# A change to a kernel

A Trainium2 kernel in raw Bass. Each change is traced through the code before it is run; then its result is given, and at the end why.

## The inputs

From the reference program:

~~~python
kernel_name = 'mk_decoder_preln_d1_seqx_r4_24f6f0'
~~~

The reference program's inputs, by name, type and shape:

~~~text
x: float32 [2, 1024, 256]
ctx_1024: float32 [2, 77, 256]
L0_attn_qkv_w: float32 [256, 768]
L0_attn_qkv_b: float32 [768]
L0_attn_out_w: float32 [256, 256]
L0_attn_out_b: float32 [256]
L0_attn_g_attn: float32 [256]
L0_attn_b_attn: float32 [256]
L0_attn_g1: float32 [256]
L0_attn_b1: float32 [256]
L0_attn_g2: float32 [256]
L0_attn_b2: float32 [256]
L0_attn_w_ctx: float32 [256, 256]
L0_attn_w_x: float32 [256, 256]
L0_attn_b_inl: float32 [256]
L0_attn_ff_w1: float32 [256, 1024]
L0_attn_ff_b1: float32 [1024]
L0_attn_ff_w2: float32 [1024, 256]
L0_attn_ff_b2: float32 [256]
L0_xattn_Wq: float32 [256, 256]
L0_xattn_bq: float32 [256]
L0_xattn_Wk: float32 [256, 256]
L0_xattn_bk: float32 [256]
L0_xattn_Wv: float32 [256, 256]
L0_xattn_bv: float32 [256]
L0_xattn_Wo: float32 [256, 256]
L0_xattn_bo: float32 [256]
L0_ffn_W_in: float32 [2040, 256]
L0_ffn_b_in: float32 [2040]
L0_ffn_W_out: float32 [256, 2040]
~~~

## The kernel

This version passes the check below. Parts that the changes do not touch are left out, as marked.

~~~python
from contextlib import ExitStack
import concourse.bass as bass
from concourse import mybir
F32 = mybir.dt.float32
F32R = mybir.dt.float32r
BF16 = mybir.dt.bfloat16
ALU = mybir.AluOpType
ACT = mybir.ActivationFunctionType
AX_X = mybir.AxisListType.X
P = 128
BATCH, SEQ, D = 2, 1024, 256
TOK = BATCH * SEQ
KT = D // P
CH = 512
NCH = TOK // CH
TPC = CH // P
HEADS, HD = 16, 16
CTX = 77
CTXP = 78
FF = 1024
FT = FF // P
# ... lines 22 to 28 left out
XQUADS = BATCH * KT * 2
XROWS = 3 * 2 * HD
CK = BATCH * CTXP
# ... lines 32 to 42 left out
QUADS = HT // 4
ITS = KT * BATCH
def layer(nc, a, out_t):
# ... lines 46 to 51 left out
    with ctx:
# ... lines 53 to 58 left out
        def sem(name):
            return ctx.enter_context(nc.semaphore(name))
# ... lines 61 to 76 left out
        stage = sb("stage", [P, QUADS, SEQ])
# ... lines 78 to 86 left out
        def v_(name, i=0, rows=P):
            at = VEC[name][0] + i
            return vec[0:rows, at:at + 1]
# ... lines 90 to 110 left out
        kbd = sb("kbd", [P, P // HD, KT * CK], F32R)
        wx4 = sb("wx4", [P, KT, 4 * D])
        sel = sb("sel", [P, 2 * P], BF16)
        xk2 = sb("xk2", [P, 2, KT, 4, CK], F32R)
        xvq = sb("xvq", [P, BATCH, KT * P // HD, 32])
        xsums = sb("xsums", [P, BATCH * KT, SEQ // HD])
        xrecip = sb("xrecip", [P, BATCH * KT, SEQ // HD])
# ... lines 118 to 124 left out
        xq2 = sb("xq2", [P, 3, 2, SEQ], F32R, s_xq2)
        s_xq2.close()
        early = sb("early", [P, 2, SEQ])
        ctx_t = early[:, 0, 0:KT * CK].rearrange("p (k n) -> p k n", k=KT)
        xk_hi = early[:, 0, KT * CK:2 * KT * CK].rearrange("p (k n) -> p k n", k=KT)
# ... lines 130 to 136 left out
        nrm_hi = sb("nrm_hi", [P, NCH, KT, CH])
# ... lines 138 to 143 left out
        xq_b[0] = sb("xq_b0", [P, 2, KT, SEQ], F32, s_late)
# ... lines 145 to 154 left out
        xq_b[1] = sb("xq_b1", [P, 2, KT, SEQ], F32, s_late)
        quot_b = [sb(f"quot_b{b}", [P, 2, KT, SEQ], F32, s_late) for b in range(BATCH)]
# ... lines 157 to 160 left out
        hid, hid_lo = with_low("hid", [P, FT, CH])
        hid_hi = sb("hid_hi", [P, FT, CH])
        wff, wff_lo = with_low("wff", [P, KT * FF + FT * D])
        wff_hi = sb("wff_hi", [P, KT * FF + FT * D])
        tree_hi = sb("tree_hi", [P, 2, KT, CH])
        xk_raw = stage[:].rearrange("p h n -> p (h n)")[:, 0:KT * 4 * CK]\
            .rearrange("p (m s n) -> p m s n", m=KT, s=4)
        x_in = [sem(f"x_in{c}") for c in range(NCH)]
        c_in, w_in3, w_out3, w_late, x0_in, out_st = [
            sem(n) for n in ("c_in", "w_in3", "w_out3", "w_late", "x0_in", "out_st")]
        passed = sem("passed")
        zeros_set, ones_set = sem("zeros_set"), sem("ones_set")
        wt_bias_in = sem("wt_bias_in")
        consts, wx01_ready = sem("consts"), sem("wx01_ready")
        class Norm:
            total, mean, d_ready, sq, sqs, var, sd, rs, bc = [
                sem(f"ln_{s}") for s in ("total", "mean", "d_ready", "sq", "sqs", "var", "sd", "rs", "bc")]
            def __init__(self, at, src, ready, per, d, bank, signals, gain=None, plus=0,
# ... lines 179 to 181 left out
                self.at = at * NCH
                self.out, self.scaled, self.hi = [sem(f"ln{at + 1}_{n}") if n in signals else None
                                                  for n in ("out", "scaled", "hi")]
            def square(self, c):
                return self.scratch[:, :, c % 2 * CH:(c % 2 + 1) * CH]
            def sum_of(self, what, c):
                return self.scratch[:, what, (2 + c % 2) * CH:(3 + c % 2) * CH]
        res1, res2, res4, res5 = sem("res1"), sem("res2"), sem("res4"), sem("res5")
# ... lines 190 to 192 left out
        ln4 = Norm(3, res, res4, 2, nrm, lambda c: 6 + c % 2, ("out",), plus=2)
        ln5 = Norm(4, res, res5, 2, nrm, lambda c: (7, 5, 3, 3)[c], ("out", "scaled", "hi"))
        rs2, r1sq, v2, sd2, xl_ready, b1_set = [
            sem(n) for n in ("rs2", "r1sq", "v2", "sd2", "xl_ready", "b1_set")]
        qk_ps, qk_hi, qk_free, v_ps, v_done = [sem(n) for n in ("qk_ps", "qk_hi", "qk_free", "v_ps", "v_done")]
        qk_st = [sem(f"qk_st{half}") for half in range(2)]
        xq_ps, xq_hi_s, xq_free, xk_ps, xk_hi_s, xk_free, xv_ps, xv_done = [
            sem(n) for n in ("xq_ps", "xq_hi_s", "xq_free", "xk_ps", "xk_hi_s", "xk_free", "xv_ps", "xv_done")]
        xk_in, xkeys = sem("xk_in"), sem("xkeys")
# ... lines 202 to 208 stand in the diff
            sem(n) for n in ("y_ready", "z_ps", "u_ready", "lag_ready", "c_ps", "c_ready", "z_set")]
        wff_in, wff_h, wff_l, ff1_ps, gelu, hid_h, hid_l, ff2_ps, x0_added = [sem(n) for n in (
            "wff_in", "wff_h", "wff_l", "ff1_ps", "gelu", "hid_h", "hid_l", "ff2_ps", "x0_added")]
        xattn_ready, xo_ps = sem("xattn_ready"), sem("xo_ps")
        lg_ps, silu_ready, dec_ready, cnt_ps, msk_ready, msk_h, msk_l, out_ps, tree_out, wt_h, wt_l = [
            sem(n) for n in ("lg_ps", "silu_ready", "dec_ready", "cnt_ps", "msk_ready", "msk_h", "msk_l", "out_ps",
                             "tree_out", "wt_h", "wt_l")]
        wt_in = [sem(f"wt_in{i}") for i in range(2)]
        class Attention:
            def __init__(self, name, steps, units, lead, causal, keys, width, scratch, bufs, recip_qd):
# ... lines 219 to 223 left out
                self.ld1, self.ld2, self.mrow, self.o_st, self.stage_free = [[sem(f"{name}_{s}{qd}") for qd in range(QUADS)]
                                                           for s in ("ld1", "ld2", "mrow", "o_st", "stage_free")]
                (self.s1_ps, self.s1_free, self.mx, self.mx_ps, self.neg, self.st_ps,
                 self.prob_ready, self.prob_masked, self.vq_ready, self.pv_ps, self.o_done,
                 self.sums_in, self.rec, self.rec_st, self.rec_free, self.den_in, self.num, self.num_last) = [
                    sem(f"{name}_{s}") if causal or s not in ("mx", "prob_masked") else None for s in (
# ... lines 230 to 233 left out
                self.late = {n: sem(f"{name}_{n}_late") for n in self.late_from}
# ... lines 235 to 259 left out
        self_steps = [(c, kt, max(0, (kt - TPC * c) * P), kt >= TPC * c, kt == 0, kt == TPC * (c + 1) - 1)
                      for c in range(SEQ // CH) for kt in range(TPC * (c + 1))]
        self_units = [(kt, i, kt * P, CH, i == kt) for i in range(SEQ // P) for kt in range(i + 1)]
        SA = Attention("sa", self_steps, self_units, 8, True, P, SEQ, (q3, k3, o3, r3),
                       (q1, k1, q2, k2, vq, prob, sums, recip, den, nrm), 0)
        def skewed(*stages, chunks=NCH):
            for step in range(chunks + max(lag for _, lag in stages)):
                for stage, lag in stages:
                    if 0 <= step - lag < chunks:
                        stage(step - lag)
        def cols_of(c):
            return slice(c * CH, (c + 1) * CH)
# ... lines 272 to 277 left out
        class Step:
            def __init__(self, g):
                self.g, self.chunk, self.tree, self.buf = g, g // TREES, g % TREES, g % 2
                self.at = slice(self.chunk * CH, (self.chunk + 1) * CH)
# ... lines 282 to 287 left out
        STEPS = TREES * NCH
        by_batch = [range(b * NCH // BATCH, (b + 1) * NCH // BATCH) for b in range(BATCH)]
        def qk_bank(c, m):
            return bank(5 + (4 * c + m) % 3 if c in by_batch[0] else m)
        UNITS = 2 * NCH
        def unit_at(u):
            return slice((u // 2) * CH, (u // 2 + 1) * CH)
# ... lines 295 to 304 left out
        def cross(n):
            return n // 4, n // 2 % 2, n % 2
# ... lines 307 to 310 left out
        def slot_of(n, i):
            if n == 0:
                return i if i < 8 else 9
            return 8 if (n, i) == (1, 0) else 9 * n + i
# ... lines 315 to 318 left out
        def q_loaded(n):
            return 16 * sum(q_parts(e) + 1 for e in range(n % 3, n + 1, 3))
# ... lines 321 to 348 left out
        def store_parts(sp, out3, part_hi, part_lo, m_of, half, at, done, r_lo):
            for r in range(3):
                part = part_lo if r == r_lo else part_hi
                sp.dma_start(out3[:, r, :, at], part[:, half, m_of, :]).then_inc(done, 16)
        def store_out(eng, A, it, qd):
            eng.wait_ge(A.o_done, 2 * (2 * it + qd) + 3)
            eng.sem_inc(passed, 1)
            eng.dma_start(A.o3[bass.ds(it, 1), 4 * qd:4 * qd + 4].rearrange("o h s d n -> (o h s d) n"),
                          stage[:, qd, :]).then_inc(A.o_st[qd], 16)
# ... lines 358 to 385 left out
        def _(sp):
# ... lines 387 to 398 left out
            def load_first(A, it, qd):
# ... lines 400 to 403 left out
                sp.dma_start(A.q1[0:4 * HD, qd, :].bitcast(F32),
                             A.q3[4 * qd:4 * qd + 4, 0, :, bass.ds(it * SEQ, SEQ)].rearrange("h d t -> d h t"))\
                    .then_inc(A.ld1[qd], 16)
                if A.causal:
                    for h in range(4):
                        sp.dma_start(A.k1[h:4 * HD:4, qd, h, :].bitcast(F32),
                                     k3[4 * qd + h, 0, :, bass.ds(it * SEQ, SEQ)]).then_inc(A.ld1[qd], 16)
            def load_second(A, it, qd):
# ... lines 412 to 415 left out
                at = bass.ds(it * SEQ, SEQ)
# ... lines 417 to 428 left out
            def attention(A, stored, per, store):
# ... lines 430 to 438 left out
                for half in range(2):
                    sp.wait_ge(stored[half], (NCH // 2 + 1) * per)
# ... lines 441 to 458 left out
            sp.wait_ge(attn_ready, NCH)
# ... lines 460 to 465 left out
            for r in range(3):
                for pair in range(4):
                    rows = slice(32 * pair, 32 * pair + 32)
                    sp.dma_start(xk_raw[32 * r:32 * r + 32, :, pair, :], (xk_lo if r == 1 else xk_hi)[rows])\
                        .then_inc(xk_in, 16)
            def load_q(n, at):
                b, m, qd = cross(n)
                for r in range(3):
                    for p in range(2):
                        rows = slice(64 * qd + 32 * p, 64 * qd + 32 * p + 32)
                        sp.dma_start(xq2[32 * r:32 * r + 32, n % 3, p, at].bitcast(F32),
                                     xq_b[b][rows, 1 if r == 2 else 0, m, at]).then_inc(xq2_in[n % 3], 16)
            def load_neg(n):
                sp.wait_ge(xmx_free, slot_of(n, 8) + 1)
                sp.dma_start(xq2[XROWS:XROWS + 2, n % 3, :, :].bitcast(F32), neg_max[:, n % 2, :].bitcast(F32))\
                    .then_inc(xq2_in[n % 3], 16)
            def load_tree(t):
                if t >= 2:
                    sp.wait_ge(wt_in[t % 2], 16 * (t // 2))
                sp.dma_start(raw_of(t), a["wt"][t]).then_inc(wt_in[t % 2], 16)
            sp.wait_ge(xkeys, 2)
            sp.wait_ge(xk_in, 16 * 12)
            for c in range(2):
# ... lines 489 to 513 stand in the diff
            sp.wait_ge(xo_ps, 2 * KT)
            for t in (6, 7):
                load_tree(t)
            for c in range(NCH):
                sp.wait_ge(tree_out, c + 2)
                sp.dma_start(out_t[:, :, c * CH:(c + 1) * CH], res[:, :, c * CH:(c + 1) * CH]).then_inc(out_st, 16)
            sp.wait_ge(out_st, 16 * NCH)
        @block.gpsimd
        def _(pool):
            def preset_keys(k1, k2, nth):
                pool.memset(k1[:].bitcast(F32), 0.0)
                pool.memset(k2[:].bitcast(F32), 0.0).then_inc(zeros_set, 1)
                pool.wait_ge(zeros_set, 3 * nth - 2)
                pool.memset(k2[2 * R2:2 * R2 + 2].bitcast(F32), 1.0).then_inc(ones_set, 1)
                pool.wait_ge(ones_set, 3 * nth - 2)
                for j in range(2):
                    row = k2[2 * R2:2 * R2 + 2, :, :, j, :].rearrange("r b p n -> r (b p) n")
                    pool.tensor_scalar(row, row.bitcast(F32), ident[2 * R2:2 * R2 + 2, 2 * R2 + j:2 * R2 + j + 1],
                                       None, ALU.mult).then_inc(ones_set, 1)
                pool.wait_ge(ones_set, 3 * nth)
            def preset_rest(q1, q2, vq, sums, nth, prob=None):
# ... lines 535 to 538 left out
                pool.memset(sums[:], 1.0).then_inc(zeros_set, 1)
                pool.wait_ge(zeros_set, 3 * nth - 1)
                pool.memset(q2[2 * R2:P].bitcast(F32), 0.0).then_inc(zeros_set, 1)
                pool.wait_ge(zeros_set, 3 * nth)
# ... lines 543 to 549 left out
            def attention(A, vals, ready):
                def copy_values(it, qd):
                    pool.wait_ge(A.pv_ps, 2 * (2 * it + qd) + 2)
                    src = vals[:, bass.ds(it, 1), :, 64 * qd:64 * qd + 64].rearrange("p o t (h d) -> p (o t) h d", h=4)
                    pool.tensor_copy(A.vq[0:A.keys, qd, :, :, 0:HD], src).then_inc(A.vq_ready, 1)
# ... lines 555 to 573 left out
            pool.wait_ge(attn_ready, NCH)
            pool.tensor_scalar(wx01[:], w3[:, :, 2 * D:3 * D], DT * DT, None, ALU.mult).then_inc(wx01_ready, 1)
            pool.memset(xvq[:], 1.0).then_inc(zeros_set, 1)
            pool.wait_ge(zeros_set, 4)
            pool.memset(xk_raw[XROWS:XROWS + 2], 1.0).then_inc(zeros_set, 1)
            pool.wait_ge(zeros_set, 5)
            pool.wait_ge(w_late, 16 * 4)
            pool.tensor_copy(sel[:], sel_f).then_inc(xkeys, 1)
            def split_weights(i):
                pool.wait_ge(wt_in[i % 2], 16 * (i // 2) + 16)
                pool.tensor_copy(rounded(hi_of(i)), raw_of(i)).then_inc(wt_h, 1)
                pool.wait_ge(wt_h, i + 1)
                pool.tensor_tensor(rounded(lo_of(i)), raw_of(i), hi_of(i), ALU.subtract).then_inc(wt_l, 1)
            pool.wait_ge(x0_in, 16)
            for c in range(NCH):
                pool.wait_ge(ln3.d_ready, 2 * (ln3.at + c) + 2)
# ... lines 590 to 618 stand in the diff
                pool.dma_start(xr3[i].rearrange("h (s n) -> (h s) n", s=HD), xrecip[:, i, :]).then_inc(xrec_st, 16)
                pool.wait_ge(xrec_st, 16 * i + 16)
# ... lines 621 to 633 stand in the diff
        def _(act):
            for t, n in ((vec[:], "vec"), (ident[:], "ident"), (caus_f[:], "causal"), (mean_w[:], "mean_w")):
                act.dma_start(t, a[n]).then_inc(c_in, 16)
            act.dma_start(vbias[:], a["vbias"]).then_inc(w_in3, 16)
            act.wait_ge(c_in, 64)
            def square(L):
                def chunk(c):
                    act.wait_ge(L.d_ready, 2 * (L.at + c) + 2)
                    if L.at + c >= 2:
                        act.wait_ge(L.sqs, L.at + c - 1)
                    act.activation(L.square(c), L.d[:, :, cols_of(c)], ACT.Square).then_inc(L.sq, 1)
                return chunk
            def deviation(L):
                def chunk(c):
                    act.wait_ge(L.var, L.at + c + 1)
                    if L.at + c >= 2:
                        act.wait_ge(L.rs, L.at + c - 1)
                    act.activation(sd[:, c % 2, 0, :], bank(L.bank(c), TPC), ACT.Sqrt, bias=v_("eps"))\
                        .then_inc(L.sd, 1)
                return chunk
            def second_deviation(c):
                act.wait_ge(v2, c + 1)
                act.activation(sd[:, c % 2, 1, :], sd[:, c % 2, 1, :], ACT.Sqrt, bias=v_("eps")).then_inc(sd2, 1)
            def first_bias(c):
                for k in range(KT):
                    act.wait_ge(ln1.scaled, 2 * c + k + 1)
                    act.activation(nrm[:, k, cols_of(c)], nrm[:, k, cols_of(c)], ACT.Identity, bias=v_("b_attn", k))\
                        .then_inc(ln1.out, 1)
            def qk_high(c):
                act.wait_ge(qk_st[c % 2], 16 * 12 * (c // 2) + 16 * 12)
                for m in range(4):
                    act.wait_ge(qk_ps, 4 * c + m + 1)
                    act.activation(part_hi[:, c % 2, m, :].bitcast(F32R), qk_bank(c, m), ACT.Identity,
                                   bias=v_("bqk", m)).then_inc(qk_hi, 1)
            for half in range(2):
                act.sem_inc(qk_st[half], 16 * 12)
            skewed((first_bias, 5), (second_deviation, 3), (deviation(ln1), 2), (square(ln1), 1))
            for c in range(NCH):
                qk_high(c)
            def attention(A):
# ... lines 674 to 691 left out
                def read_out(it, qd, c):
# ... lines 693 to 695 left out
                    act.activation(stage[:, qd, c * CH:(c + 1) * CH], bank(4), ACT.Copy).then_inc(A.o_done, 1)
# ... lines 697 to 701 left out
            for half in range(2):
                act.wait_ge(qk_st[half], 16 * 12 * (NCH // 2 + 1))
            attention(SA)
            def attention_out(c):
                for m in range(KT):
                    act.wait_ge(op_ps, 2 * c + m + 1)
                    act.activation(attn_o[:, m, cols_of(c)], bank(2 * (c % 2) + m), ACT.Identity, bias=v_("bo", m))\
# ... lines 709 to 715 left out
            def context_term(c):
                act.wait_ge(c_ps, 2 * c + 2)
                act.wait_ge(res1, c + 1)
                for m in range(KT):
                    act.activation(attn_o[:, m, cols_of(c)], bank(2 * c + m), ACT.Identity, bias=v_("binl", m))\
                        .then_inc(c_ready, 1)
            skewed((first_state, 5), (context_term, 6), (deviation(ln2), 3), (square(ln2), 2), (attention_out, 0))
            def drive(n, u):
                act.wait_ge(z_ps, UNITS * n + 2 * (u // 2) + 2)
                if n > 0:
                    act.wait_ge(lag_ready, UNITS * (n - 1) + u + 1)
                if n == 0:
                    act.activation(state(n + 1)[:, u % 2, unit_at(u)], bank(u), ACT.Tanh, bias=v_("binl", u % 2))\
# ... lines 729 to 731 left out
            def set_context(n, u):
                act.wait_ge(u_ready, UNITS * n + u + 1)
                act.activation(bank(u), attn_o[:, u % 2, unit_at(u)], ACT.Copy).then_inc(z_set, 1)
            for n in range(NITER):
                for c in range(NCH):
# ... lines 737 to 741 left out
                    if n == NITER - 1 and c == 2:
                        square(ln3)(0)
# ... lines 744 to 747 left out
            def third_high(c):
                for k in range(KT):
                    act.wait_ge(ln3.scaled, 2 * c + k + 1)
                    act.activation(rounded(nrm_hi[:, c, k, :]), nrm[:, k, cols_of(c)], ACT.Identity,
                                   bias=v_("b2", k)).then_inc(ln3.hi, 1)
            def context_keys():
                for m in range(KT):
                    act.wait_ge(xk_ps, m + 1)
                    act.activation(xk_hi[:, m, :].bitcast(F32R), bank(4 + m, BATCH * CTXP), ACT.Identity,
                                   bias=v_("xbk", m)).then_inc(xk_hi_s, 1)
            deviation(ln3)(0)
            square(ln3)(1)
            third_high(0)
            deviation(ln3)(1)
# ... lines 762 to 765 left out
            def xq_high(c, m):
                act.wait_ge(xq_ps, 2 * c + m + 1)
                act.wait_ge(x0_added, 2 * NCH)
                act.activation(rounded(xq_part(c, m, 0)), bank(xq_bank(c)), ACT.Identity, bias=v_("xbq", m))\
                    .then_inc(xq_hi_s, 1)
            for c in range(NCH):
                norm, nc = norm_beside(c)
                for m in range(FT + 1):
                    if m < FT:
                        act.wait_ge(ff1_ps, FT * c + m + 1)
                        if m == 0:
                            act.wait_ge(ff2_ps, c + 1)
                        act.activation(hid[:, m, :], bank(ff1_bank(m)), ACT.Gelu, bias=v_("ffb1", m)).then_inc(gelu, 1)
                    if m > 0:
                        act.wait_ge(gelu, FT * c + m + 4)
                        act.activation(rounded(hid_hi[:, m - 1, :]), hid[:, m - 1, :], ACT.Copy).then_inc(hid_h, 1)
                    if m == 3:
                        square(norm)(nc)
                    if m == 5 and c == 3:
                        xq_high(1, 0)
                deviation(norm)(nc)
# ... lines 787 to 791 left out
                if c == 0:
                    third_high(2)
                    square(ln3)(3)
                    deviation(ln3)(3)
                    third_high(3)
            def cross_exp(g):
                for p in range(2):
                    act.wait_ge(xst_ps, 2 * g + p + 1)
                    if g >= 2:
                        act.wait_ge(xpv_ps, g - 1)
                    act.activation(xprob[0:CTX, g % 2, p, :, :], psum[0:CTX, 2 * p:2 * p + 2, :], ACT.Exp, scale=SCALE)\
                        .then_inc(xprob_ready, 1)
            def cross_out(g):
# ... lines 805 to 811 stand in the diff
                cross_exp(g)
                if g > 0:
                    cross_out(g - 1)
                if g == 0:
                    xq_high(2, 1)
                if g == 1:
                    square(ln4)(3)
                if g == 2:
# ... lines 820 to 830 stand in the diff
                if c >= 2:
                    act.wait_ge(lg_ps, TREES * (c - 1))
                act.activation(rounded(tree_hi[:, c % 2]), nrm[:, :, cols_of(c)], ACT.Copy).then_inc(ln5.hi, 1)
            tree_high(0)
            tree_high(1)
            act.wait_ge(wt_bias_in, 16)
# ... lines 837 to 849 left out
            def last_norm(g):
                if g == 6:
                    square(ln5)(2)
                if g == 7:
                    deviation(ln5)(2)
                if g == 9:
                    tree_high(2)
                    square(ln5)(3)
                if g == 10:
                    deviation(ln5)(3)
# ... lines 860 to 863 left out
        def _(dve):
# ... lines 865 to 880 left out
            def total_squares(L):
                def chunk(c):
                    dve.wait_ge(L.sq, L.at + c + 1)
                    if L.at + c >= 2:
                        dve.wait_ge(L.var, L.at + c - 1)
                    dve.tensor_tensor(L.sum_of(1, c), L.square(c)[:, 0], L.square(c)[:, 1], ALU.add).then_inc(L.sqs, 1)
                return chunk
# ... lines 888 to 894 left out
            def scale(L):
                def chunk(c):
                    dve.wait_ge(L.bc, L.at + c + 1)
                    for k in range(KT):
                        at, r = nrm[:, k, cols_of(c)], bank(L.bank(c))
                        if L.gain:
                            dve.scalar_tensor_tensor(at, at, v_(L.gain, k), r, ALU.mult, ALU.mult).then_inc(L.scaled, 1)
                        else:
                            dve.tensor_tensor(at, at, r, ALU.mult).then_inc(L.out, 1)
                return chunk
            dve.wait_ge(c_in, 64)
            dve.tensor_scalar(b1_scaled[:], vec[:, VEC["b1"][0]:VEC["b1"][0] + KT], 1 / (DT * DT), None, ALU.mult)\
                .then_inc(b1_set, 1)
            def invert_first(c):
# ... lines 909 to 914 left out
                dve.tensor_tensor(r2, r, r, ALU.mult).then_inc(r1sq, 1)
                dve.wait_ge(r1sq, c + 1)
                dve.tensor_tensor(sd[:, c % 2, 1, :], r2, bank(ln1.bank(c), TPC), ALU.mult).then_inc(v2, 1)
# ... lines 918 to 920 left out
            def scale_twice(c):
                dve.wait_ge(ln1.bc, c + 1)
                for k in range(KT):
                    at = res[:, k, cols_of(c)]
                    dve.tensor_tensor(at, at, bank(ln1.bank(c)), ALU.mult).then_inc(rs2, 1)
                dve.wait_ge(rs2, 2 * c + 2)
                for k in range(KT):
                    dve.scalar_tensor_tensor(nrm[:, k, cols_of(c)], res[:, k, cols_of(c)], v_("g_attn", k), bank(4),
                                             ALU.mult, ALU.mult).then_inc(ln1.scaled, 1)
# ... lines 930 to 950 left out
            def attention(A, ready, beside=None):
# ... lines 952 to 977 left out
                def negate(it, qd):
# ... lines 979 to 981 left out
                    dve.tensor_scalar(neg_max[:, qd, :], psum[0:32, 7, 0:P], -1.0, None, ALU.mult).then_inc(A.neg, 1)
# ... lines 983 to 1016 left out
                def normalize(c):
# ... lines 1018 to 1030 left out
                    dve.tensor_tensor(num, num, den, ALU.mult).then_inc(ready, 1)
# ... lines 1032 to 1045 left out
            def add_state(c):
                for m in range(KT):
                    dve.wait_ge(y_ready, UNITS * NITER + 2 * c + m + 1)
                    at = res[:, m, cols_of(c)]
                    dve.scalar_tensor_tensor(at, nrm[:, m, cols_of(c)], DT * DT, at, ALU.mult, ALU.add).then_inc(res2, 1)
# ... lines 1051 to 1055 left out
            def advance(n, u):
                now, nxt = state(n)[:, u % 2, unit_at(u)], state(n + 1)[:, u % 2, unit_at(u)]
                dve.wait_ge(u_ready, UNITS * n + u + 1)
                if n == 0:
                    dve.scalar_tensor_tensor(nxt, now, 1 - DT * DT, nxt, ALU.mult, ALU.add).then_inc(y_ready, 1)
                else:
                    dve.wait_ge(lag_ready, UNITS * (n - 1) + u + 1)
                    dve.scalar_tensor_tensor(nxt, lag[:, u % 2, unit_at(u)], DT - 1, nxt, ALU.mult, ALU.add)\
                        .then_inc(y_ready, 1)
            def look_back(n, u):
                dve.wait_ge(y_ready, UNITS * (n + 1) + u + 1)
                dve.scalar_tensor_tensor(lag[:, u % 2, unit_at(u)], state(n + 1)[:, u % 2, unit_at(u)],
                                         -(2 - DT - DT * DT) / (1 - DT), state(n)[:, u % 2, unit_at(u)],
                                         ALU.mult, ALU.add).then_inc(lag_ready, 1)
# ... lines 1070 to 1073 left out
            def context_values():
                for m in range(KT):
                    dve.wait_ge(xk_hi_s, m + 1)
                    dve.scalar_tensor_tensor(xk_lo[:, m, :].bitcast(F32R), bank(4 + m, BATCH * CTXP), v_("xbk", m),
                                             xk_hi[:, m, :], ALU.add, ALU.subtract).then_inc(xk_free, 1)
                for b in range(BATCH):
                    dve.wait_ge(xv_ps, b + 1)
                    dve.wait_ge(zeros_set, 4)
                    dve.tensor_tensor(xvq[0:CTX, b, :, 0:HD], bank(6 + b, D)[0:CTX].rearrange("p (h d) -> p h d", d=HD),
                                      xvbias[0:CTX, :].rearrange("p (h d) -> p h d", d=HD), ALU.add).then_inc(xv_done, 1)
# ... lines 1084 to 1092 left out
            for c in range(NCH):
                if c == 2:
                    center(ln3)(0)
                if c == 3:
                    total_squares(ln3)(0)
# ... lines 1098 to 1105 left out
            total_squares(ln3)(1)
# ... lines 1107 to 1112 left out
            dve.sem_inc(res4, 2)
            def xq_low(c, m):
                dve.wait_ge(xq_hi_s, 2 * c + m + 1)
                dve.scalar_tensor_tensor(rounded(xq_part(c, m, 1)), bank(xq_bank(c)), v_("xbq", m),
                                         xq_part(c, m, 0), ALU.add, ALU.subtract).then_inc(xq_free, 1)
            def cross_max(n, i):
                at = slot_of(n, i)
                dve.wait_ge(xmx_ps, at + 1)
                dve.tensor_reduce(xrow_max[:, n % 2, :].rearrange("q (j p i) -> q p j i", j=2, p=2)[:, :, :, i],
                                  bank(slot_bank(at), 4 * CTXP).rearrange("q (p j k) -> q p j k", p=2, j=2),
                                  AX_X, ALU.max).then_inc(xmx_free, 1)
            def cross_neg(n):
                at = slot_of(n, 8)
                dve.wait_ge(xmx_ps, at + 1)
                if n >= 2:
                    dve.wait_ge(xq2_in[(n - 2) % 3], q_loaded(n - 2))
                dve.tensor_scalar(neg_max[:, n % 2, :], bank(slot_bank(at), P)[0:32], -1.0, None, ALU.mult)\
                    .then_inc(xmx_free, 1)
            for c in range(NCH):
# ... lines 1132 to 1137 left out
                for m in range(FT):
                    dve.wait_ge(hid_h, FT * c + m + 1)
# ... lines 1140 to 1143 left out
                    if m == 4:
                        total_squares(norm)(nc)
# ... lines 1146 to 1154 left out
                if c == 0:
                    center(ln3)(3)
                    third_low(2)
                    for stage in (total_squares, invert, scale):
                        stage(ln3)(3)
# ... lines 1160 to 1162 left out
                if c == 3:
                    for i in range(8):
                        cross_max(0, i)
                    cross_max(1, 0)
                    cross_neg(0)
                    for i in range(1, 8):
                        cross_max(1, i)
                dve.wait_ge(ff2_ps, c + 2)
                dve.wait_ge(x0_added, 2 * c + 2)
                for m in range(KT):
                    at = res[:, m, cols_of(c)]
                    dve.scalar_tensor_tensor(at, bank(4 + m), v_("ffb2", m), at, ALU.add, ALU.add).then_inc(res4, 1)
            def add_cross(c, m):
                dve.wait_ge(xo_ps, 2 * c + m + 1)
                at = res[:, m, cols_of(c)]
# ... lines 1178 to 1188 stand in the diff
                dve.wait_ge(ln5.hi, c + 1)
                at = cols_of(c)
                dve.tensor_tensor(rounded(nrm_lo[:, :, at]), nrm[:, :, at], tree_hi[:, c % 2], ALU.subtract)\
                    .then_inc(ln5.scaled, 1)
            cross_neg(1)
            total(ln4)(3)
            xq_low(2, 0)
            for g in range(2 * XQUADS):
                n, s = g // 2, g % 2
                if s == 0 and 2 <= n + 1 < XQUADS:
                    cross_neg(n + 1)
# ... lines 1200 to 1206 stand in the diff
                if g == 1:
                    center(ln4)(3)
                if g == 2:
                    total_squares(ln4)(3)
                if g == 3:
# ... lines 1212 to 1242 stand in the diff
                dve.wait_ge(lg_ps, st.g + 1)
                if st.g >= 2:
                    dve.wait_ge(cnt_ps, st.g - 1)
                dve.tensor_scalar(decide[:, st.buf, :], bank(logit_bank(st.g, 0)), wt_bias[:, st.tree, 0:1], 0.0,
                                  ALU.add, ALU.is_gt).then_inc(dec_ready, 1)
            def mask(st):
# ... lines 1249 to 1252 left out
                dve.scalar_tensor_tensor(masked[:, st.buf], psum[:, 4:6, :], 0.0, silu[:, st.buf],
                                         ALU.is_equal, ALU.mult).then_inc(msk_ready, 1)
# ... lines 1255 to 1262 left out
            def last_norm(g):
# ... lines 1264 to 1277 left out
                if g == 7:
                    total_squares(ln5)(2)
# ... lines 1280 to 1285 left out
                if g == 10:
                    total_squares(ln5)(3)
# ... lines 1288 to 1294 left out
        def _(pe):
# ... lines 1296 to 1301 left out
            def variance(L):
                def chunk(c):
                    pe.wait_ge(L.sqs, L.at + c + 1)
                    for t in range(TPC):
                        mm = pe.matmul(bank(L.bank(c))[:, t:t + 1], L.sum_of(1, c)[:, t * P:(t + 1) * P],
                                       mean_w[:, 0:1], start=True, stop=True)
                    mm.then_inc(L.var, 1)
                return chunk
# ... lines 1310 to 1342 left out
            def qk_beside(u):
# ... lines 1344 to 1347 left out
                if u == 33:
                    pe.wait_ge(qk_free, 3 + 4 * NCH)
# ... lines 1350 to 1442 left out
            pe.wait_ge(qk_free, 3 + 4 * NCH // BATCH)
            pe.wait_ge(consts, 1)
            attention(SA, qk_beside)
            def project(w, at, src, ready, per, done, bank_of, read):
                def chunk(c):
# ... lines 1448 to 1450 left out
                    for m in range(KT):
# ... lines 1452 to 1454 left out
                        mm.then_inc(done, 1)
                return chunk
            pe.wait_ge(w_out3, 48)
            def context_part(c):
# ... lines 1459 to 1462 left out
                for m in range(KT):
# ... lines 1464 to 1466 left out
                    mm.then_inc(c_ps, 1)
# ... lines 1468 to 1470 left out
            def xq_projection(c, m):
                pe.wait_ge(ln4.out, 2 * c + 2)
                pe.wait_ge(xq_free, 2 * c + m)
                for k in range(KT):
                    mm = pe.matmul(bank(xq_bank(c)), wx4[:, k, m * P:(m + 1) * P], nrm[:, k, cols_of(c)],
                                   start=k == 0, stop=k == 1)
                mm.then_inc(xq_ps, 1)
            def cross_unit(n, i):
                b, m, qd = cross(n)
                at = slot_of(n, i)
                pe.wait_ge(xkeys, 2)
                pe.wait_ge(xq_hi_s, 2 * (2 * b + i // 4) + m + 1)
                if at >= 2:
                    pe.wait_ge(xmx_free, at - 1)
                else:
                    pe.wait_ge(gelu, FT * NCH + 4)
                pe.matmul(bank(slot_bank(at), 4 * CTXP).rearrange("q (h k) -> q h k", h=4),
                          rounded(xq_b[b][:, 0, m, i * P:(i + 1) * P]),
                          kbd[:, 4 * qd:4 * qd + 4, m * CK + b * CTXP:m * CK + (b + 1) * CTXP],
                          start=True, stop=True).then_inc(xmx_ps, 1)
            def cross_turn(n):
                at = slot_of(n, 8)
                pe.wait_ge(xmx_free, max(at - 1, slot_of(n, 7) + 1))
                pe.transpose(bank(slot_bank(at), P)[0:32], xrow_max[:, n % 2, :], ident[:]).then_inc(xmx_ps, 1)
            def cross_scores(g, p):
# ... lines 1496 to 1504 left out
                mm.then_inc(xst_ps, 1)
            def cross_weigh(g):
# ... lines 1507 to 1509 left out
                if g > 0:
                    pe.wait_ge(xo_done, g)
# ... lines 1512 to 1523 left out
            def advance(n, c):
                pe.wait_ge(y_ready, UNITS * n + 2 * c + 2)
                if n == 0:
                    pe.wait_ge(c_ready, 2 * c + 2)
                else:
                    pe.wait_ge(z_set, UNITS * (n - 1) + 2 * c + 2)
# ... lines 1530 to 1534 left out
            for n in range(NITER):
                for c in range(NCH):
# ... lines 1537 to 1539 left out
            variance(ln3)(0)
            pe.wait_ge(w_late, 16 * 4)
            pe.wait_ge(u_ready, UNITS * NITER - 2)
# ... lines 1543 to 1548 left out
            variance(ln3)(1)
            pe.wait_ge(u_ready, UNITS * NITER)
# ... lines 1551 to 1556 left out
            def beside_last(k):
                if k in (2, 3):
                    for i in range(3 * k - 6, 3 * k - 3):
                        cross_unit(0, i)
                if k == 4:
                    cross_unit(0, 6)
                    cross_unit(0, 7)
                    cross_unit(1, 0)
                if k == 5:
                    cross_turn(0)
                if k in (5, 6, 7):
                    for i in {5: (1, 2), 6: (3, 4, 5), 7: (6, 7)}[k]:
                        cross_unit(1, i)
            pe.wait_ge(wff_l, NITER)
            for c in range(NCH):
                norm, nc = norm_beside(c)
                pe.wait_ge(ln3.out, 2 * c + 2)
                for m in range(FT):
                    pe.wait_ge(gelu, FT * c + m + 1)
                    if c == 0 and m == 3:
                        pe.wait_ge(ln3.scaled, 4)
                    for k in range(KT):
                        at = slice(k * FF + m * P, k * FF + (m + 1) * P)
                        mm = three(pe, bank(ff1_bank(m)), wff_hi[:, at], wff_lo[:, at], nrm_hi[:, c, k, :],
                                   nrm_lo[:, k, cols_of(c)], k == 0, k == KT - 1)
                    mm.then_inc(ff1_ps, 1)
                    if m == 3 and c == 3:
                        xq_projection(1, 0)
# ... lines 1585 to 1590 left out
                pe.wait_ge(res4, 2 * c + 2)
                for k in range(FT):
                    pe.wait_ge(hid_l, FT * c + k + 1)
                    for m in range(KT):
                        at = slice(KT * FF + k * D + m * P, KT * FF + k * D + (m + 1) * P)
                        mm = three(pe, bank(4 + m), wff_hi[:, at], wff_lo[:, at], hid_hi[:, k, :], hid_lo[:, k, :],
                                   k == 0, k == FT - 1)
                    if k == 0:
                        variance(norm)(nc)
                    if k == 1 and c == 3:
                        xq_projection(1, 1)
                    if k == 2:
                        spread_out(norm)(nc)
                    if c == 2 and k in (3, 5):
                        xq_projection(0, (k - 3) // 2)
                    if c == 3:
                        beside_last(k)
# ... lines 1608 to 1616 stand in the diff
                    pe.wait_ge(xq2_in[n % 3], q_loaded(n))
# ... lines 1618 to 1633 stand in the diff
                    pe.wait_ge(xq_free, 6)
                    mean(ln4)(3)
                if g == 2:
                    variance(ln4)(3)
                if g == 3:
# ... lines 1639 to 1662 stand in the diff
                if st.tree == 0:
                    pe.wait_ge(ln5.scaled, st.chunk + 1)
                if st.chunk == 0:
                    pe.wait_ge(wt_l, st.tree + 1)
                hi, lo = hi_of(st.tree), lo_of(st.tree)
                for half in range(2):
# ... lines 1669 to 1675 left out
            def counts(st):
                pe.wait_ge(dec_ready, st.g + 1)
                if st.g == 0:
                    pe.wait_ge(xo_done, 2 * XQUADS)
# ... lines 1680 to 1698 left out
            def last_norm(g):
# ... lines 1700 to 1707 left out
                if g == 6:
                    pe.wait_ge(res5, 2 * NCH)
                    mean(ln5)(2)
                if g == 7:
                    variance(ln5)(2)
# ... lines 1713 to 1717 left out
                if g == 10:
                    variance(ln5)(3)
# ... lines 1720 to 1788 left out
~~~

## The check

Each version is built for the chip and then run in the instruction-level simulator with its race detector on. The run must end, and the outputs must be finite and agree with the reference within bounds. A version can fail by a data race, a semaphore race, a deadlock, NaN or inf, wrong values, a read of memory that it has not written, or a refusal by the build. The simulator fills memory that was never written with NaN and refuses most reads of bytes that still belong to an earlier tile. The race detector takes semaphore waits and drains, with what follows from them, as order. Queue order serves between TensorE's matmuls and transposes, except in the row-tile case below; on another engine it does not order a compute instruction's write after an earlier compute instruction's read, whatever the distance. It also counts as data races, when nothing orders them, two engines on one PSUM bank and 32-partition quadrant, reads included; two matmuls from different row tiles of one tiling mode into one bank and quadrant; and two Pool instructions in which different Q7 cores both read or both write the same 16 partitions, the cores being counted from each operand's start partition. A wait on an engine's compute instruction covers its earlier compute instructions. Most reads of SBUF or PSUM bytes last written under another tensor's name are refused, padding included.

## Change 1, to the kernel above

~~~diff
--- before.py
+++ after.py
@@ -202,7 +202,7 @@
         xmx_ps, xmx_free, xst_ps, xprob_ready, xpv_ps, xo_done = [
             sem(n) for n in ("xmx_ps", "xmx_free", "xst_ps", "xprob_ready", "xpv_ps", "xo_done")]
         xq2_in = [sem(f"xq2_in{i}") for i in range(3)]
-        xpack_in = [sem(f"xpack_in{i}") for i in range(2)]
+        xnum_in, xsum_in = [sem(f"xnum_in{i}") for i in range(2)], sem("xsum_in")
         xrec, xrec_st, xden_in = sem("xrec"), sem("xrec_st"), sem("xden_in")
         attn_ready, op_ps, ctx_ready = sem("attn_ready"), sem("op_ps"), sem("ctx_ready")
         y_ready, z_ps, u_ready, lag_ready, c_ps, c_ready, z_set = [
@@ -489,25 +489,36 @@
                 sp.wait_ge(xq_free, 2 * c + 1)
                 for n in range(2):
                     load_q(n, slice(c * CH, (c + 1) * CH))
+            def pack_values(n):
+                b, m, qd = cross(n)
+                sp.wait_ge(xo_done, 2 * n + 2)
+                for h in range(4):
+                    sp.dma_start(quot_b[b][64 * qd + HD * h:64 * qd + HD * h + HD, 0, m, :],
+                                 stage[32 * h:32 * h + HD, qd, :]).then_inc(xnum_in[qd], 16)
             load_neg(0)
-            load_neg(1)
-            for n in range(2, XQUADS):
-                b, m, qd = cross(n)
-                sp.wait_ge(xq_free, 2 * (2 * b + 1) + m + 1)
-                if n == 2:
-                    sp.wait_ge(ff1_ps, FT * NCH)
-                else:
-                    sp.wait_ge(xst_ps, 4 * (n - 2))
-                load_q(n, slice(0, SEQ))
+            for n in range(XQUADS):
+                if n + 1 < XQUADS:
+                    load_neg(n + 1)
+                if n + 2 < XQUADS:
+                    b, m, qd = cross(n + 2)
+                    sp.wait_ge(xq_free, 2 * (2 * b + 1) + m + 1)
+                    if n == 0:
+                        sp.wait_ge(ff1_ps, FT * NCH)
+                    else:
+                        sp.wait_ge(xst_ps, 4 * n)
+                    load_q(n + 2, slice(0, SEQ))
+                if n >= 1:
+                    pack_values(n - 1)
                 if n == 5:
                     sp.wait_ge(xq2_in[0], q_loaded(3))
-                    sp.wait_ge(xmx_ps, slot_of(3, 7) + 1)
                     load_tree(0)
+                if n == 6:
                     load_tree(1)
-                load_neg(n)
-            sp.wait_ge(xq2_in[1], q_loaded(7))
-            for t in (2, 3):
-                load_tree(t)
+                if n == 7:
+                    sp.wait_ge(xq2_in[1], q_loaded(7))
+                    load_tree(2)
+            pack_values(XQUADS - 1)
+            load_tree(3)
             sp.wait_ge(xpv_ps, 2 * XQUADS)
             for t in (4, 5):
                 load_tree(t)
@@ -590,29 +601,24 @@
                 for m in range(KT):
                     pool.tensor_tensor(res[:, m, cols_of(c)], res[:, m, cols_of(c)], x0[:, m, cols_of(c)], ALU.add)\
                         .then_inc(x0_added, 1)
-                if c == 1:
-                    pool.wait_ge(xk_hi_s, KT)
-                    pool.wait_ge(c_ps, UNITS)
-                    for h in range(P // HD):
-                        ins = pool.tensor_scalar(kbd[:, h, :].rearrange("p (k n) -> p k n", k=KT), xk_hi, v_("hmask", h),
-                                                 None, ALU.mult)
-                    ins.then_inc(zeros_set, 1)
-                    pool.wait_ge(xk_in, 16 * 12)
-                    pool.wait_ge(zeros_set, 6)
-                    for j in range(2):
-                        ins = pool.tensor_scalar(xk2[0:XROWS + 2, j].rearrange("p m s n -> p (m s) n"),
-                                                 xk_raw[0:XROWS + 2].rearrange("p m s n -> p (m s) n"),
-                                                 v_("jmask", j, XROWS + 2), None, ALU.mult)
-                    ins.then_inc(xkeys, 1)
-                    pool.wait_ge(xkeys, 2)
-            def pack_cross(n):
+            pool.wait_ge(xk_hi_s, KT)
+            pool.wait_ge(c_ps, UNITS)
+            for h in range(P // HD):
+                ins = pool.tensor_scalar(kbd[:, h, :].rearrange("p (k n) -> p k n", k=KT), xk_hi, v_("hmask", h),
+                                         None, ALU.mult)
+            ins.then_inc(zeros_set, 1)
+            pool.wait_ge(xk_in, 16 * 12)
+            pool.wait_ge(zeros_set, 6)
+            for j in range(2):
+                ins = pool.tensor_scalar(xk2[0:XROWS + 2, j].rearrange("p m s n -> p (m s) n"),
+                                         xk_raw[0:XROWS + 2].rearrange("p m s n -> p (m s) n"),
+                                         v_("jmask", j, XROWS + 2), None, ALU.mult)
+            ins.then_inc(xkeys, 1)
+            pool.wait_ge(xkeys, 2)
+            def pack_sums(n):
                 b, m, qd = cross(n)
-                done = xpack_in[n % 2]
                 pool.wait_ge(xo_done, 2 * n + 2)
-                pool.dma_start(xsums[64 * qd:64 * qd + 64, 2 * b + m, :], stage[HD:P:32, qd, :]).then_inc(done, 16)
-                for h in range(4):
-                    pool.dma_start(quot_b[b][64 * qd + HD * h:64 * qd + HD * h + HD, 0, m, :],
-                                   stage[32 * h:32 * h + HD, qd, :]).then_inc(done, 16)
+                pool.dma_start(xsums[64 * qd:64 * qd + 64, 2 * b + m, :], stage[HD:P:32, qd, :]).then_inc(xsum_in, 16)
             def spread_cross(i):
                 b, m = i // KT, i % KT
                 pool.wait_ge(xrec, i + 1)
@@ -621,13 +627,20 @@
                 pool.dma_start(quot_b[b][:, 1, m, :],
                                xr3[i].rearrange("h (u n) -> h u n", u=1).to_broadcast([HT, HD, SEQ]))\
                     .then_inc(xden_in, 16)
-            for n in range(XQUADS):
-                pack_cross(n)
+            for n in range(4):
+                pack_sums(n)
                 if n % 2 == 1:
                     spread_cross(n // 2)
-                if n in (5, 6):
-                    for t in ((0, 1) if n == 5 else (2, 3)):
-                        split_weights(t)
+            pack_sums(4)
+            pack_sums(5)
+            split_weights(0)
+            spread_cross(2)
+            pack_sums(6)
+            split_weights(1)
+            pack_sums(7)
+            for t in (2, 3):
+                split_weights(t)
+            spread_cross(3)
             for t in range(4, TREES):
                 split_weights(t)
         @block.scalar
@@ -805,7 +818,8 @@
                 n = g // 2
                 act.wait_ge(xpv_ps, g + 1)
                 if n >= 2 and g % 2 == 0:
-                    act.wait_ge(xpack_in[n % 2], 16 * 5 * (n // 2))
+                    act.wait_ge(xnum_in[n % 2], 16 * 4 * (n // 2))
+                    act.wait_ge(xsum_in, 16 * (n - 1))
                 act.activation(stage[:, n % 2, g % 2 * CH:(g % 2 + 1) * CH], bank(4), ACT.Copy).then_inc(xo_done, 1)
             xq_high(2, 0)
             for g in range(2 * XQUADS):
@@ -820,11 +834,10 @@
                     deviation(ln4)(3)
                 if g in (4, 5):
                     xq_high(3, g - 4)
-                if g == 14:
-                    square(ln5)(0)
+                if g in (13, 14):
+                    square(ln5)(g - 13)
+            deviation(ln5)(0)
             cross_out(2 * XQUADS - 1)
-            square(ln5)(1)
-            deviation(ln5)(0)
             deviation(ln5)(1)
             def tree_high(c):
                 act.wait_ge(ln5.out, 2 * c + 2)
@@ -1178,11 +1191,12 @@
                 dve.scalar_tensor_tensor(at, bank(xo_bank(c, m)), v_("xbo", m), at, ALU.add, ALU.add).then_inc(res5, 1)
             def invert_cross(i):
                 b, m = i // KT, i % KT
-                for qd in range(2):
-                    dve.wait_ge(xpack_in[qd], 16 * 5 * (i + 1))
+                dve.wait_ge(xsum_in, 16 * (2 * i + 2))
                 dve.reciprocal(xrecip[:, i, :], xsums[:, i, :]).then_inc(xrec, 1)
             def normalize_cross(c):
                 dve.wait_ge(xden_in, 16 * KT * (c // 2 + 1))
+                for qd in range(2):
+                    dve.wait_ge(xnum_in[qd], 16 * 4 * 2 * (c // 2 + 1))
                 num, den = [quot_b[c // 2][:, i, :, c % 2 * CH:(c % 2 + 1) * CH] for i in range(2)]
                 dve.tensor_tensor(num, num, den, ALU.mult).then_inc(xattn_ready, 1)
             def tree_low(c):
@@ -1200,7 +1214,7 @@
                 if g == 4:
                     scale(ln4)(3)
                 if n + 2 < XQUADS:
-                    for i in range(4 * s, 4 * s + 4):
+                    for i in range(4 * s, 4 * s + 3):
                         cross_max(n + 2, i)
                 if g == 0:
                     xq_low(2, 1)
@@ -1212,31 +1226,34 @@
                     invert(ln4)(3)
                 if g in (4, 5):
                     xq_low(3, g - 4)
+                if n + 2 < XQUADS:
+                    cross_max(n + 2, 4 * s + 3)
                 if g in (6, 9, 14):
                     invert_cross({6: 0, 9: 1, 14: 2}[g])
-                if g == 12:
+                if g == 11:
                     normalize_cross(0)
                     add_cross(0, 0)
-                if g == 13:
+                if g == 12:
                     normalize_cross(1)
                     add_cross(0, 1)
                     total(ln5)(0)
                     add_cross(1, 0)
-                if g == 14:
+                if g == 13:
                     center(ln5)(0)
                     add_cross(1, 1)
                     total(ln5)(1)
-                if g == 15:
+                if g == 14:
                     total_squares(ln5)(0)
                     center(ln5)(1)
+                if g == 15:
+                    total_squares(ln5)(1)
             invert(ln5)(0)
-            total_squares(ln5)(1)
             scale(ln5)(0)
             tree_low(0)
             invert(ln5)(1)
             scale(ln5)(1)
+            invert_cross(3)
             tree_low(1)
-            invert_cross(3)
             dve.sem_inc(tree_out, 1)
             dve.wait_ge(wt_bias_in, 16)
             def decisions(st):
@@ -1608,9 +1625,8 @@
                     if c == 0 and k in (3, 5, 7):
                         (mean, variance, spread_out)[(k - 3) // 2](ln3)(3)
                 mm.then_inc(ff2_ps, 1)
-            pe.wait_ge(res4, 2 * NCH + 2)
+            xq_projection(2, 0)
             cross_turn(1)
-            xq_projection(2, 0)
             for g in range(2 * XQUADS):
                 n, s = g // 2, g % 2
                 if s == 0:
@@ -1618,16 +1634,17 @@
                     if 2 <= n + 1 < XQUADS:
                         cross_turn(n + 1)
                 cross_scores(g, 0)
+                if g == 0:
+                    pe.wait_ge(res4, 2 * NCH + 2)
                 if n + 2 < XQUADS:
                     cross_unit(n + 2, 4 * s)
                 cross_scores(g, 1)
                 if n + 2 < XQUADS:
                     cross_unit(n + 2, 4 * s + 1)
-                    cross_unit(n + 2, 4 * s + 2)
                 if g > 0:
                     cross_weigh(g - 1)
                 if n + 2 < XQUADS:
-                    cross_unit(n + 2, 4 * s + 3)
+                    cross_unit(n + 2, 4 * s + 2)
                 if g == 0:
                     xq_projection(2, 1)
                 if g == 1:
@@ -1639,24 +1656,27 @@
                     spread_out(ln4)(3)
                 if g in (4, 5):
                     xq_projection(3, g - 4)
-                if g == 12:
+                if n + 2 < XQUADS:
+                    cross_unit(n + 2, 4 * s + 3)
+                if g == 11:
                     pe.wait_ge(xq_free, 8)
                     cross_project(0, 0)
-                if g == 13:
+                if g == 12:
                     pe.wait_ge(xmx_free, slot_of(XQUADS - 1, 8) + 1)
                     cross_project(0, 1)
                     cross_project(1, 0)
-                if g == 14:
+                if g == 13:
                     mean(ln5)(0)
                     pe.wait_ge(res5, 2)
                     cross_project(1, 1)
-                if g == 15:
+                if g == 14:
                     variance(ln5)(0)
                     pe.wait_ge(res5, 3)
                     mean(ln5)(1)
+                if g == 15:
+                    variance(ln5)(1)
             cross_weigh(2 * XQUADS - 1)
             spread_out(ln5)(0)
-            variance(ln5)(1)
             spread_out(ln5)(1)
             pe.wait_ge(xkeys, 1)
             def logits(st):
~~~

### Trace

1. Hunks in order.
 - `xpack_in[2]` becomes `xnum_in[2]` plus a single `xsum_in`.
 - SP gains `pack_values` (`stage` to `quot_b`), an interleaved loop over `load_neg`, `load_q` and `pack_values`, and moved tree loads. The wait on `xmx_ps` is dropped.
 - Pool: the `kbd`/`xk2` fill moves after the `x0` loop, `pack_cross` shrinks to `pack_sums`, and the splits are unrolled among the spreads.
 - Act: `cross_out` waits on both new semaphores, and the ln5 squares move.
 - DVE: `invert_cross` and `normalize_cross` wait differently, the fourth `cross_max` comes later, and the normalize/add/ln5 steps shift by one `g`.
 - PE: `xq_projection(2, 0)` moves ahead of `cross_turn(1)`, the `res4` wait moves into g=0, the fourth `cross_unit` comes later, and the projections shift.

2. Can the new SP loop block?
 - Trip n=0: `load_neg(1)` waits for `cross_neg(1)`, which DVE issues before its loop. `load_q(2)` waits `ff1_ps`.
 - Trip n=3: `load_neg(4)` needs `cross_neg(4)` at DVE g=6. `load_q(5)` needs `xst_ps` 12, reached at PE g=5. `pack_values(2)` needs `xo_done` 6, from `cross_out(5)`.
 - PE at g=8 needs `q_loaded(4)`, and trip 3 has issued its last part.
 - Trip n=7 skips both loads and packs 6; `pack_values(7)` follows. No trip waits on something later than itself.

3. The dropped `sp.wait_ge(xmx_ps, slot_of(3, 7) + 1)`: does it leave `load_tree(0)` unordered against `cross_unit(3, 7)`? At n=5 the loop has passed `sp.wait_ge(xst_ps, 4 * n)`, that is 20, reached by scores of g=9. `cross_unit(3, 7)` is issued at PE g=3, so the later PE wait covers it. `raw_of` is not printed, but the dropped order is kept.

4. Pool's `kbd` hoist.
 - The `x0` additions for c=2, 3 now precede the keys. They need ln3 `d_ready`; DVE's `center(ln3)(3)` is at c=0 of its feed-forward loop.
 - `xkeys` 2 gates `cross_unit`, first used in `beside_last` at c=3.
 - SP's `xkeys` wait comes before `load_q`, needed only at the cross loop. No cycle appears in the printed lines.

5. Pool's tail.
 - `split_weights(0)` waits for `load_tree(0)`, issued in SP trip 5 after `pack_values(4)` (`xo_done` 10).
 - `spread_cross(2)` waits `xrec` 3, from `invert_cross(2)` at DVE g=14, which waits `xsum_in` 96, already issued by packs 0 to 5.
 - `pack_sums(6)` then runs; `cross_out(14)` needs only 96.
 - `invert_cross(3)` waits 128. Packs 6 and 7 need `xo_done` 16, and `cross_out(15)` follows `deviation(ln5)(0)`, whose variance is at PE g=14. No cycle.

6. `xnum_in[qd]`: can a wait be met by mixed increments?
 - n=0 puts four DMAs (64) on `xnum_in[0]`. The next user, n=2, is issued after `xo_done` 6, and Act reached that only after `act.wait_ge(xnum_in[n % 2], 16 * 4 * (n // 2))` = 64 at g=4.
 - n=4 likewise follows the wait for 128 at g=8. The DVE wait of 128 can only be met by n=0 and n=2. Each wait has its full set of increments, so this semaphore is sound.

7. `xsum_in`: is one semaphore enough for all eight packs? `pool.wait_ge(xo_done, 2 * n + 2)` precedes each DMA.
 - Pack 0 is issued once `xo_done` is 2, and pack 1 once it is 4.
 - Between them Pool runs nothing that waits on `xsum_in`. `spread_cross(0)` stands after pack 1.
 - Act reaches `xo_done` 4 by `cross_out(2)` and `cross_out(3)`, both n=1, and the new waits sit under `if n >= 2`.
 - So packs 0 and 1 may be in flight together on one semaphore.

8. Which waits see that overlap?
 - DVE: `invert_cross(0)` waits 32. Pack 2 follows `spread_cross(0)`, hence `xrec` 1, hence the 32. The same holds for 64 (pack 4 after `spread_cross(1)`) and 96 (pack 6 after `spread_cross(2)`). Those waits have complete sets.
 - Act: `cross_out(4)`, n=2, waits `xsum_in` >= 16, meant for pack 0, and pack 1 may already be adding. Does anything make pack 0 land first? Both are Pool-issued DMAs. The Trainium skill's DMA page says descriptors on one queue start in order but nothing orders completion across the 16 engines, and that two DMAs in flight sharing one semaphore let a wait pass before the earlier has landed.
 - So 16 can be reached with, say, 12 from pack 0 and 4 from pack 1.

9. Does another wait cover it? At g=4 Act also waits `xnum_in[0]` 64, but those are SP's DMAs reading other rows, `stage[32 * h:32 * h + HD, qd, :]`. They say nothing of pack 0's read of `stage[HD:P:32, 0, :]`. `xpv_ps` 5 comes from PE, and no printed wait links it to `xsum_in` before this point: `invert_cross(0)` is at DVE g=6. Nothing closes it.

10. Consequence at that place: the ACTIVATE writes `stage[:, 0, 0:CH]` while pack 0 may still read rows 16, 48, 80 and 112. The ill-defined wait precedes that write. n=4 waits 48 with packs 2 and 3 both possibly open, and n=6 waits 80 with packs 4 and 5. For odd n the count (32, 64, 96) is closed by Pool's spread. The removed form used `xpack_in[n % 2]`, where pack n+2 could only follow Act's wait for pack n; that separation is lost for the sums.

11. Remaining PE/DVE shifts.
 - At g=11 PE waits `xq_free` 8, given by `xq_low(3, 1)` at DVE g=5. `normalize_cross(0)` waits `xden_in` 32 from `spread_cross(1)` after `invert_cross(1)` at g=9.
 - `xmx_free` for slot (7, 8) is given at DVE g=12, before `normalize_cross(1)`.
 - `cross_unit(n+2, 4s+3)` and its `cross_max` moved together, so slots keep their order.
 - The banks of `cross_turn(1)` and `xq_projection(2, 0)` against the moved `res4` wait depend on unprinted `slot_bank` and `xq_bank`. No claim is made there.

12. Weighing. Liveness closes and `xnum_in` is sound. The one open fault is `xsum_in`: at n=2 (again at 4 and 6) Act's wait can be met by increments of two unordered DMAs. It rests on missing order, not on timing, so a detector that works from order should report it on any schedule. The wait comes before the `stage` overwrite, so a semaphore race is forecast first, with a data race on `stage` as the next possibility.

Verdict before the run: it fails with a semaphore race (chance of passing: 17 in 100).

### Result

The version failed with a semaphore race.

~~~text
SemaphoreRace: Activation (I-2372) waits for semaphore $173 xsum_in >= 16, which can be met by Pool (I-1009) (incremented it to 16) and also by Pool (I-1011) (incremented it to 32): on hardware the wait may pass after either.
~~~

## Trying a fix

Step 8 found it: Activation's `xsum_in` >= 16 is `cross_out(4)`, and the two Pool increments, to 16 and 32, are packs 0 and 1. Counting each even/odd pair whole (32, 64, 96) mends n=2, 4 and 6 without another semaphore.

~~~diff
--- before.py
+++ after.py
@@ -820,5 +820,5 @@
                 if n >= 2 and g % 2 == 0:
                     act.wait_ge(xnum_in[n % 2], 16 * 4 * (n // 2))
-                    act.wait_ge(xsum_in, 16 * (n - 1))
+                    act.wait_ge(xsum_in, 16 * (n // 2 * 2))
                 act.activation(stage[:, n % 2, g % 2 * CH:(g % 2 + 1) * CH], bank(4), ACT.Copy).then_inc(xo_done, 1)
             xq_high(2, 0)
~~~

For n=2, 4 and 6 the wait now counts both packs of the preceding pair; odd n keeps its count. The next pack follows `spread_cross`, hence `invert_cross` and those same increments. The added pack needs only earlier `xo_done`, so no cycle arises. The main risk is a hidden second fault: `split_weights(0)` now precedes `spread_cross(2)`, and the moved PE work uses banks whose maps are not printed. Chance of passing: 77 in 100.

The patched version passed the check.

The run confirms that 32, 64 and 96 close the even waits; the patched version was not run on a chip. The patch cures the fault with more order than needed: at n=2, 4 and 6, `cross_out` also waits for pack 1, 3 or 5, which reads the other half of `stage`, and gives up that overlap. The pass covers the moved splits and PE work only together; no run isolated those hunks.

## Why change 1 failed

A wait on a DMA semaphore stands for one transfer only if no later transfer's increments can help to meet it. The Trainium skill's DMA page gives the reason: a DMA posts its 16 in parts from independent engines. Before the change `xpack_in[n % 2]` kept the two buffers apart, and pack n+2 could be issued only after Act's wait for pack n. After the change, for even n, pack n+1 can add to the same `xsum_in` before Act's wait for pack n has passed, so a chip could overwrite `stage` while pack 0 reads it, corrupting sums (not run).

The trace in hindsight. The forecast was right, and steps 7 to 9 decided it. Step 11 left `slot_bank` and `xq_bank` open; the failing run does not settle those, but the patched version keeps that rearrangement and passes. The possible `stage` data race of step 12 was not reported, and the pair-wise counts remove its cause.

To carry over. When a change merges per-buffer DMA semaphores into one, check for each wait whether a later DMA on that semaphore can be issued before the awaited one has landed, since its partial increments can meet the threshold.
